# A change to a kernel

A Trainium2 kernel in raw Bass. Each change is traced through the code before it is run; then its result is given, and at the end why.

## The inputs

The reference program's inputs, by name, type and shape:

~~~text
x: float32 [2, 512, 1024]
ctx_4096: float32 [2, 1024, 1024]
L0_xattn_x1_scale: float32 [1]
L0_xattn_x1_zp: float32 [1]
L0_xattn_x2_scale: float32 [1]
L0_xattn_x2_zp: float32 [1]
L0_ffn_gate_w: float32 [1025, 3]
L0_ffn_gate_b: float32 [3]
L0_ffn_w1: float32 [3, 1024, 1024]
L0_ffn_b1: float32 [3, 1024]
L0_ffn_w2: float32 [3, 1024, 1024]
L0_ffn_b2: float32 [3, 1024]
~~~

## The kernel

This version passes the check below. Parts that the changes do not touch are left out, as marked.

~~~python
from contextlib import ExitStack
import struct
import concourse.bass as bass
from concourse import mybir
B, S, D = 2, 512, 1024
KC = 1024
P = 128
NE = 3
TOP_K = 2
VISION = int(S * 0.3)
LN_EPS = 1e-5
OFF = 1024.0
FILL = struct.unpack("f", struct.pack("I", 0x64006400))[0]
TT = S // P
KT = D // P
H = D // 2
# ... lines 17 to 43 left out
def place(order, n):
    for e, items in order.items():
        if n in items:
            return e, items.index(n) + 1
Q1T_BANK = [4, 5, 4, 5, 2, 3, 4, 4]
CONST_BANK = 7
GATE_BANK = 6
ATT_BANK = [[0, 2, 4, 6], [2, 6, 0, 2]]
COL_BANK = [6, 4]
ROW_BANK = [7, 5]
B1T_BANK = 5
HT_BANK = [[0, 0, 0, 0], [2, 4, 4, 4]]
LOGIT_BANK = 5
TURN_BANK = [0, 4]
# ... lines 58 to 62 left out
PRODUCTS = [(0, X_BANK, True, 0, 0),
            (1, Y_BANK, True, 0, 0),
            (0, X_BANK, False, 0, 1),
            (2, Z_BANK, True, 2, 1),
            (1, X_BANK, False, 2, 1),
# ... lines 68 to 76 stand in the diff
    x_v = x.rearrange("b (t p) d -> (b t) p d", p=P)
    out_v = out.rearrange("b (t p) d -> (b t) p d", p=P)
    ctx_v = ctx_in.rearrange("b (k p) n -> (b k) p n", p=P)
    w1_v = w1.rearrange("e (k p) n -> p (e k) n", p=P)
    w2_v = w2.rearrange("e (k p) n -> p (e k) n", p=P)
    b1_v = b1.rearrange("e (f p) -> (e f) p", p=P)
    with ExitStack() as st:
# ... lines 84 to 92 left out
        def sem(name):
            return st.enter_context(nc.semaphore(name))
# ... lines 95 to 101 left out
        raw = sb("raw", [P, RAW, D], F32)
        xres = sb("xres", [P, B * TT, D], F32)
        hT_hi = sb("hT_hi", [P, KT, S], F32R)
        hT_lo = sb("hT_lo", [P, KT, S], F32R)
        act_at = at[0]
        act_f = sb("act_f", [P, KT, S], F32)
        a_hi, a_lo = [], []
        for i in range(3):
            a_hi.append(sb(f"a_hi{i}", [P, TT, 2 * P], F32R))
# ... lines 111 to 117 stand in the diff
        q1T = []
        for b in range(B):
            q1T.append(sb(f"q1T{b}", [P, KT, S], F16, o)); o += KT * S * 2
        q1 = sb("q1", [P, 2, D], F16, o); o += 2 * D * 2
        q1c = q1[:].bitcast(U8).rearrange("p k (n two) -> p k n two", two=2)[:, :, :, 0]
        term_cols = sb("term_cols", [P, H], F32R, o); o += H * 4
        term_rows = sb("term_rows", [P, S], F32R, o); o += S * 4
        full_cols = sb("full_cols", [P, H], F32, o); o += H * 4
        full_rows = sb("full_rows", [P, S], F32, o); o += S * 4
        gwn = sb("gwn", [KT, P * NE], F32, o); o += P * NE * 4
        b1n = sb("b1n", [NE * KT, P], F32, o); o += P * 4
# ... lines 129 to 131 left out
        h_junk = sb("h_junk", [P, D], F32, w_slot[0])
# ... lines 133 to 146 left out
        pick_logit = sb("pick_logit", [8, 4], F32)
# ... lines 148 to 155 left out
        h_rstd = sb("h_rstd", [P, B * TT], F32)
# ... lines 157 to 164 left out
        gbias = sb("gbias", [P, NE], F32)
        lg = sb("lg", [P, NE, TT], F32)
        ex = sb("ex", [P, NE, TT], F32)
        sc = sb("sc", [P, NE, TT], F32)
        sel = sb("sel", [P, 8, TT], F32)
# ... lines 170 to 174 left out
        dot = sb("dot", [P, NE, TT], F32)
        ps = st.enter_context(nc.psum_tensor("ps", [P, 8, 512], F32))
        x_in = [sem(f"x_in{i}") for i in range(B * TT)]
# ... lines 178 to 187 left out
        dots_done = sem("dots_done")
# ... lines 189 to 191 left out
        b2_in = sem("b2_in")
# ... lines 193 to 199 left out
        h_rstd_ready = sem("h_rstd_ready")
# ... lines 201 to 213 left out
        hT_ps = sem("hT_ps")
# ... lines 215 to 219 left out
        ratio_read = sem("ratio_read")
        logitT_ps = sem("logitT_ps")
        logitT_ready = sem("logitT_ready")
        logit_ps = sem("logit_ps")
        exp_in = sem("exp_in")
        exp_ready = sem("exp_ready")
# ... lines 226 to 246 left out
        y2_done = sem("y2_done")
        b2_used = sem("b2_used")
        out_done = [sem(f"out_done{b}") for b in range(B)]
# ... lines 250 to 264 left out
        def store_results(eng, b):
            for i in (1, 4, 5, 6):
                _, _, _, first, half = PRODUCTS[i]
                for j in range(2):
                    eng.wait_ge(y2_done, 2 * NP * (TOP_K * b + TOP_K - 1) + 2 * i + j + 1)
# ... lines 270 to 272 left out
        def _(sp):
            def load_x(i):
                sp.dma_start(xres[:, i, :], x_v[i]).then_inc(x_in[i], 16)
            def load_ctx(c):
                if c >= RAW:
                    wait_codes(sp, c - RAW)
                sp.dma_start(raw[:, c % RAW, :], ctx_v[c]).then_inc(raw_in[c % RAW], 16)
            def load_quarter(p, r, v, rows, half):
                for c in range(2):
                    slot = 2 * r + c
                    sp.dma_start(raw[:, slot, :].rearrange("p (k n) -> p k n", k=2),
                                 v[:, bass.ds(rows + 2 * c, 2), half * H:(half + 1) * H]
                                 ).then_inc(raw_in[slot], 16)
            def load_w1(p, q, e):
                if p == 0:
                    for slot in (2 * q, 2 * q + 1):
                        wait_codes(sp, RAW + slot)
                else:
                    last = (7, 8, 9, 10)[q]
                    sp.wait_ge(w_lo_ready, 2 * (QUARTERS * (p - 1) + last) + 2)
                load_quarter(p, q, w1_v, e * KT + 4 * (q % 2), q // 2)
            def load_w2(p, q, e):
# ... lines 295 to 300 stand in the diff
            load_x(3)
            load_ctx(0)
            load_ctx(1)
# ... lines 304 to 321 left out
            sp.dma_start(gate_rows[:], gate_w[0:D, :].rearrange("(a d) e -> a (d e)", a=1).to_broadcast([P, D * NE])
                         ).then_inc(rows_in, 16)
            for p in range(PAIRS):
                sp.wait_ge(sel_ready, p + 1)
# ... lines 326 to 340 stand in the diff
            for b in range(B):
                sp.wait_ge(out_done[b], 16 * 2 * TT)
        @block.gpsimd
        def _(pool):
            G = nc.gpsimd
            steps = [0]
            def then(ins):
                steps[0] += 1
                ins.then_inc(pool_step, 1)
                pool.wait_ge(pool_step, steps[0])
# ... lines 351 to 365 left out
            def x_rstd(i, n):
                cols = slice(i, i + n)
# ... lines 368 to 371 left out
            def h_power(i):
                col = slice(i, i + 1)
                pool.wait_ge(h_stats_ready, i + 1)
                then(G.tensor_scalar(h_var[:, col], mvh[:, col, 1], LN_EPS, None, ALU.add))
                then(G.tensor_tensor(h_rstd[:, col], h_var[:, col], neg_half[:, 0:1], ALU.pow))
            def h_offset(i):
                col = slice(i, i + 1)
                G.tensor_scalar(h_shift[:, col], mvh[:, i, 0:1], h_rstd[:, col], -1.0, ALU.mult, ALU.mult
                                ).then_inc(h_rstd_ready, 1)
# ... lines 381 to 383 left out
            def quant_ctx(c):
# ... lines 385 to 387 left out
                G.tensor_scalar(ctxc[c // KT][:, c % KT, :], raw[:, c % RAW, :], inv2, qp[:, 3:4],
                                ALU.mult, ALU.add).then_inc(ctx_quant["pool"], 1)
            def quant_x(i):
# ... lines 391 to 394 left out
                G.tensor_scalar(q1c[:, i % 2, :], xres[:, i, :], q1_scale[:, i:i + 1], q1_bias[:, i:i + 1],
                                ALU.mult, ALU.add).then_inc(q1_ready["pool"], 1)
            def second_h_tile(t):
                i = TT + t
                if t == 0:
                    pool.wait_ge(b2_used, TOP_K * TT)
                else:
                    pool.wait_ge(hT_ps, i)
                pool.wait_ge(h_rstd_ready, i + 1)
                G.tensor_scalar(b2row[:], xres[:, i, :], h_rstd[:, i:i + 1], h_shift[:, i:i + 1],
                                ALU.mult, ALU.add).then_inc(h_ready["pool"], 1)
            def h_tile(t):
                if t >= 2:
                    pool.wait_ge(hT_ps, t - 1)
                pool.wait_ge(h_rstd_ready, t + 1)
                G.tensor_scalar(hbuf[:, t % 2, :], xres[:, t, :], h_rstd[:, t:t + 1], h_shift[:, t:t + 1],
                                ALU.mult, ALU.add).then_inc(h_ready["pool"], 1)
# ... lines 412 to 428 left out
            h_power(0)
            h_offset(0)
# ... lines 431 to 433 left out
            h_power(1)
            h_offset(1)
            h_tile(1)
            h_power(2)
            h_offset(2)
            h_tile(2)
            h_power(3)
            h_offset(3)
# ... lines 442 to 450 stand in the diff
                                accum_op=ALU.add).then_inc(done, 16)
            def t3_sum(p):
                for slot in (2, 3, 4, 5):
# ... lines 454 to 460 left out
                pool.wait_ge(t2_in, 32 * p + 32)
                pool.wait_ge(w_lo_ready, 2 * (QUARTERS * p + 5) + 2)
                add_regions(10, 6, t4_in)
# ... lines 464 to 469 stand in the diff
            second_h_tile(1)
            t4_sum(1)
            second_h_tile(2)
            second_h_tile(3)
            for p in range(TOP_K, PAIRS):
# ... lines 475 to 478 left out
        def _(act):
# ... lines 480 to 493 left out
            def h_tile(t):
                if t >= 2:
                    act.wait_ge(hT_ps, t - 1)
                act.wait_ge(h_rstd_ready, t + 1)
# ... lines 498 to 528 left out
            def sum_h(b, t):
                i = b * TT + t
                act.wait_ge(h_rstd_ready, i + 1)
                if i:
                    act.wait_ge(abs_ready, i)
                if i == TT:
                    act.wait_ge(y2_done, 2 * NP - 2)
                junk = ps[:, Z_BANK:Z_BANK + 2, :].rearrange("p a n -> p (a n)") if b else h_junk[:]
                nc.scalar.activation(junk, xres[:, i, :], ACT.Abs,
                                     bias=h_shift[:, i:i + 1], scale=h_rstd[:, i:i + 1],
                                     accum_out=absum[:, i:i + 1]).then_inc(abs_ready, 1)
            def split_h(b, t):
                i = b * TT + t
                act.wait_ge(hT_ps, i + 1)
                if b:
                    act.wait_ge(g1_done, TOP_K * KT)
                for c in range(2):
                    nc.scalar.activation(hT_hi[:, 4 * c:4 * c + 4, t * P:(t + 1) * P],
                                         ps[:, HT_BANK[b][t] + c, :].rearrange("p (k s) -> p k s", k=4),
                                         ACT.Copy).then_inc(hT_hi_ready, 1)
# ... lines 549 to 562 stand in the diff
                    act.wait_ge(g2_done, 2 * NP * (p - 1) + 2 * (q + 4))
                elif p == 0 and q == 0:
                    act.wait_ge(abs_ready, TT)
                elif p == 0 and q in (2, 3):
                    act.wait_ge(attn_done, B * TT)
# ... lines 568 to 571 left out
                elif q > 7:
                    act.wait_ge(g2_done, 2 * NP * p + 2 * (q - 7))
# ... lines 574 to 583 left out
                nc.scalar.activation(w_hi[n % SLOTS][:, 2 * c:2 * c + 2, :], region(q)[:, 2 * c:2 * c + 2, :],
                                     ACT.Copy).then_inc(w_hi_ready, 1)
# ... lines 586 to 588 left out
            def s1_hi(p, k):
                act.wait_ge(s1_ready, TT * p + k + 1)
                nc.scalar.activation(a_hi[2][:, k, :], act_f[:, k, 2 * P:4 * P], ACT.Copy).then_inc(s1_hi_ready, 1)
            def late_hi(p, j):
                act.wait_ge(g2_done, 2 * NP * p + 2 * (j + 1))
# ... lines 594 to 605 left out
                nc.scalar.activation(dst[:], src, ACT.Copy).then_inc(late_hi_ready, 1)
            with nc.allow_non_contiguous_dma(reason="small operands"):
                for i, a in enumerate((s1, z1, s2, z2)):
                    act.dma_start(small[:, i:i + 1], a.rearrange("(a e) -> a e", a=1)).then_inc(scales_in, 16)
                act.dma_start(small[:, 4:4 + NE], gate_w[D:D + 1, :]).then_inc(small_in, 16)
                act.dma_start(small[:, 4 + NE:4 + 2 * NE], gate_b.rearrange("(a e) -> a e", a=1)
                              ).then_inc(small_in, 16)
                act.dma_start(gwn[:], gate_w[0:D, :].rearrange("(k p) e -> k (p e)", p=P)).then_inc(small_in, 16)
# ... lines 614 to 635 left out
            sum_h(0, 2)
            quant_ctx(15)
            split_h(0, 2)
# ... lines 639 to 647 stand in the diff
            w_hi_chunk(0, 1)
            w_hi_chunk(1, 0)
            w_hi_chunk(1, 1)
            act.wait_ge(b1T_ready, 1)
            for p in range(PAIRS):
                b, s = p // TOP_K, p % TOP_K
                e = act.value_load(expert[0:1, p:p + 1], min_val=0, max_val=NE - 1)
                for ee in range(NE):
                    with act.If(e == ee):
                        nc.scalar.preload_act_table(EXPERT_ACT[ee])
                        for f in range(KT):
# ... lines 659 to 664 left out
                            nc.scalar.activation(act_f[:, f, :], ps[:, G1_BANK + f % 2, :], EXPERT_ACT[ee],
                                                 bias=bias)
                            if f == 0 and p == 0:
                                act.wait_ge(hT_ps, TT)
                            if f == TT and p == 0:
                                act.wait_ge(attn_done, B * TT)
                            nc.scalar.activation(a_hi[f // TT][:, f % TT, :], ps[:, G1_BANK + f % 2, 0:2 * P],
# ... lines 672 to 674 left out
                            if p == 0 and f == 2:
                                pass
# ... lines 677 to 683 left out
                                w_hi_quarter(QUARTERS * p + 5)
                            if p == 1 and 1 <= f <= TT:
                                sum_h(1, f - 1)
# ... lines 687 to 692 stand in the diff
                    split_h(1, 1)
                w_hi_quarter(q + 7)
# ... lines 695 to 701 stand in the diff
                late_hi(p, 3)
                if p == 1:
                    split_h(1, 3)
# ... lines 705 to 709 left out
        def _(dve):
            steps = [0]
            def then(ins):
                steps[0] += 1
                ins.then_inc(dve_step, 1)
                dve.wait_ge(dve_step, steps[0])
            V = nc.vector
            stats_order = []
            def tile_stats(i, src, mv, done):
# ... lines 719 to 721 left out
                for c in range(2):
                    last = V.bn_stats(bn[:, n, c, :], src[:, c * H:(c + 1) * H])
# ... lines 724 to 729 left out
            def h_stats(i):
                dve.wait_ge(x1_ready, i + 1)
                tile_stats(i, xres[:, i, :], mvh, h_stats_ready)
# ... lines 733 to 735 left out
            def quant_ctx(c):
# ... lines 737 to 739 left out
                V.tensor_scalar(ctxc[c // KT][:, c % KT, :], raw[:, c % RAW, :], inv2, qp[:, 3:4],
                                ALU.mult, ALU.add).then_inc(ctx_quant["dve"], 1)
            def quant_x(i):
# ... lines 743 to 746 left out
                V.tensor_scalar(q1c[:, i % 2, :], xres[:, i, :], q1_scale[:, i:i + 1], q1_bias[:, i:i + 1],
                                ALU.mult, ALU.add).then_inc(q1_ready["dve"], 1)
            def h_tile(t):
                if t >= 2:
                    dve.wait_ge(hT_ps, t - 1)
                dve.wait_ge(h_rstd_ready, t + 1)
                V.tensor_scalar(hbuf[:, t % 2, :], xres[:, t, :], h_rstd[:, t:t + 1], h_shift[:, t:t + 1],
                                ALU.mult, ALU.add).then_inc(h_ready["dve"], 1)
            def load_q1T(i):
                dve.wait_ge(q1T_ps, i + 1)
                dve.wait_ge(off1_ready, 1)
                V.tensor_scalar(q1T[i // TT][:, :, i % TT * P:(i % TT + 1) * P],
                                ps[:, Q1T_BANK[i], :].bitcast(F16).rearrange("p (k s) -> p k s", k=KT),
                                off1, None, ALU.add).then_inc(q1T_ready["dve"], 1)
            def split_row_term(b):
                dve.wait_ge(row_hi, 2 * b + 2)
                V.scalar_tensor_tensor(out=term_rows[:], in0=term_rows[:].bitcast(F32), scalar=lo_sign[:, 3:4],
                                       in1=full_rows[:], op0=ALU.mult, op1=ALU.add).then_inc(row_term_ready, 1)
            def split_col_term(b):
                dve.wait_ge(col_hi, 2 * b + 2)
                V.scalar_tensor_tensor(out=term_cols[:], in0=term_cols[:].bitcast(F32), scalar=lo_sign[:, 1:2],
                                       in1=full_cols[:], op0=ALU.mult, op1=ALU.add).then_inc(col_term_ready, 1)
            def attn_add(b, t):
                i = b * TT + t
                dve.wait_ge(attn_done, i + 1)
                for c in range(2):
                    xt = xres[:, i, c * H:(c + 1) * H]
                    last = V.scalar_tensor_tensor(out=xt, in0=ps[:, ATT_BANK[b][t] + c, :], scalar=s12, in1=xt,
                                                  op0=ALU.mult, op1=ALU.add)
                last.then_inc(x1_ready, 1)
            def h_lo(b, t):
                i = b * TT + t
                for c in range(2):
                    dve.wait_ge(hT_hi_ready, 2 * i + c + 1)
                    V.tensor_tensor(hT_lo[:, 4 * c:4 * c + 4, t * P:(t + 1) * P],
                                    ps[:, HT_BANK[b][t] + c, :].rearrange("p (k s) -> p k s", k=4),
                                    hT_hi[:, 4 * c:4 * c + 4, t * P:(t + 1) * P].bitcast(F32),
                                    ALU.subtract).then_inc(hT_lo_ready, 1)
# ... lines 785 to 789 left out
            def router_bias(b):
# ... lines 791 to 793 left out
                V.tensor_reduce(vts[:], ps[:, RATIO_BANK[b], 0:2 * TT].rearrange("p (a t) -> p a t", a=2),
                                AX.X, ALU.add).then_inc(ratio_read, 1)
                dve.wait_ge(ratio_read, b + 1)
                then(V.tensor_scalar(ratio[:, 0:1], vts[:, 0:1], 1.0 / (VISION * D), 1e-8, ALU.mult, ALU.add))
                then(V.reciprocal(ratio[:, 1:2], ratio[:, 0:1]))
                then(V.tensor_scalar(ratio[:, 2:3], vts[:, 1:2], 1.0 / ((S - VISION) * D), ratio[:, 1:2],
# ... lines 800 to 814 stand in the diff
                                       op0=ALU.subtract, op1=ALU.mult, accum_out=dot[:, e, t:t + 1]
# ... lines 816 to 854 stand in the diff
                                       op0=ALU.add, op1=ALU.mult)
                then(V.scalar_tensor_tensor(out=one(5), in0=one(3), scalar=2.0, in1=one(2),
                                            op0=ALU.mult, op1=ALU.max))
                then(V.tensor_tensor(one(6), one(4), one(5), ALU.add))
# ... lines 859 to 864 stand in the diff
                then(V.tensor_tensor(e, d, ex[:, 2, :], ALU.add))
                V.tensor_tensor(mid, mid, c, ALU.max)
                then(V.reciprocal(f, e))
                V.tensor_tensor(top, top, f, ALU.mult)
                then(V.tensor_tensor(mid, mid, f, ALU.mult))
                then(V.tensor_tensor(a, top, mid, ALU.add))
                then(V.tensor_scalar(c, a, 1e-8, None, ALU.add))
                then(V.reciprocal(a, c))
                V.tensor_tensor(gate[:, 8 * b:8 * b + 4], top, a, ALU.mult)
                then(V.tensor_tensor(gate[:, 8 * b + 4:8 * b + 8], mid, a, ALU.mult))
                then(V.tensor_scalar(minus_gate[:, 8 * b:8 * b + 8], gate[:, 8 * b:8 * b + 8], -1.0, None, ALU.mult))
            def w_lo_chunk(n, c):
                dve.wait_ge(w_hi_ready, 2 * n + c + 1)
                V.tensor_tensor(w_lo[n % SLOTS][:, 2 * c:2 * c + 2, :], region(n % QUARTERS)[:, 2 * c:2 * c + 2, :],
                                w_hi[n % SLOTS][:, 2 * c:2 * c + 2, :].bitcast(F32), ALU.subtract
                                ).then_inc(w_lo_ready, 1)
            def w_lo_quarter(n):
                for c in range(2):
                    w_lo_chunk(n, c)
            def t1_sum(p):
                dve.wait_ge(t4_in, 32 * p + 32)
                dve.wait_ge(w_lo_ready, 2 * (QUARTERS * p + 6) + 2)
                V.tensor_tensor(region(7), region(6), region(9), ALU.subtract).then_inc(t1_ready, 1)
            def a_lo_block(p, f):
                V.tensor_tensor(a_lo[f // TT][:, f % TT, :], act_f[:, f, 0:2 * P],
                                a_hi[f // TT][:, f % TT, :].bitcast(F32), ALU.subtract).then_inc(a_lo_ready, 1)
            def s3_sum(p, k):
                dve.wait_ge(a_lo_ready, KT * p + k + 1)
                V.tensor_tensor(act_f[:, k, 0:2 * P], act_f[:, k, 0:2 * P], act_f[:, k, 2 * P:4 * P],
                                ALU.subtract).then_inc(s3_ready, 1)
            def s1_sum(p, k):
                dve.wait_ge(s3_ready, TT * p + k + 1)
                V.tensor_tensor(act_f[:, k, 2 * P:4 * P], act_f[:, TT + k, 2 * P:4 * P], act_f[:, k, 2 * P:4 * P],
                                ALU.subtract).then_inc(s1_ready, 1)
            def s1_lo(p, k):
                dve.wait_ge(s1_hi_ready, TT * p + k + 1)
                V.tensor_tensor(a_lo[2][:, k, :], act_f[:, k, 2 * P:4 * P], a_hi[2][:, k, :].bitcast(F32),
                                ALU.subtract).then_inc(s1_lo_ready, 1)
            def s2_sum(p, k):
                dve.wait_ge(s1_lo_ready, TT * p + k + 1)
                V.scalar_tensor_tensor(out=act_f[:, k, 2 * P:4 * P], in0=act_f[:, TT + k, 2 * P:4 * P], scalar=-1.0,
                                       in1=act_f[:, k, 0:2 * P], op0=ALU.mult, op1=ALU.subtract
                                       ).then_inc(s2_ready, 1)
            def s4_sum(p, k):
                dve.wait_ge(s2_ready, TT * p + k + 1)
                dve.wait_ge(a_lo_ready, KT * p + TT + k + 1)
                V.scalar_tensor_tensor(out=act_f[:, TT + k, 0:2 * P], in0=act_f[:, TT + k, 0:2 * P], scalar=-1.0,
                                       in1=act_f[:, k, 2 * P:4 * P], op0=ALU.mult, op1=ALU.subtract
                                       ).then_inc(s4_ready, 1)
            def late_lo(p, j):
                slot, f, c = ((0, 0, 2 * P), (1, 0, 0), (0, TT, 0), (2, TT, 2 * P))[j]
                dve.wait_ge(late_hi_ready, 4 * p + j + 1)
                V.tensor_tensor(a_lo[slot][:], act_f[:, f:f + TT, c:c + 2 * P], a_hi[slot][:].bitcast(F32),
                                ALU.subtract).then_inc(late_lo_ready, 1)
# ... lines 919 to 925 stand in the diff
            def result(p, i):
# ... lines 927 to 934 stand in the diff
                    t = first + j
                    xt = xres[:, p // TOP_K * TT + t, half * H:(half + 1) * H]
                    signed = (gate, minus_gate)[half]
                    V.scalar_tensor_tensor(out=xt, in0=ps[:, bank + j, :], scalar=signed[:, p * TT + t:p * TT + t + 1],
                                           in1=xt, op0=ALU.mult, op1=ALU.add).then_inc(y2_done, 1)
            def x_constant():
                dve.wait_ge(scales_ps, 1)
                then(V.tensor_copy(qp[:], ps[:, CONST_BANK, 0:4]))
                V.reciprocal(inv1, qp[:, 0:1]).then_inc(inv1_ready, 1)
                dve.wait_ge(inv1_ready, 1)
            def x_offset():
                then(V.tensor_copy(code1[:, 0:1], qp[:, 1:2]))
                then(V.tensor_copy(mid1, code1[:, 0:1]))
                V.tensor_tensor(d1, mid1, qp[:, 1:2], ALU.subtract)
                V.tensor_scalar(off1, mid1, -1.0, -OFF, ALU.mult, ALU.add).then_inc(off1_ready, 1)
# ... lines 950 to 952 left out
            def q1_scales(i, n):
                cols = slice(i, i + n)
                dve.wait_ge(q1_rstd_ready, i + n)
                then(V.tensor_scalar(q1_scale[:, cols], q1_rstd[:, cols], inv1, None, ALU.mult))
                for j in range(i, i + n):
                    ins = V.scalar_tensor_tensor(out=q1_bias[:, j:j + 1], in0=mvx[:, j, 0:1],
# ... lines 959 to 961 left out
            def term_constants():
# ... lines 963 to 977 left out
                V.scalar_tensor_tensor(out=row_bias, in0=is_row, scalar=cd, in1=is_col,
                                       op0=ALU.mult, op1=ALU.add).then_inc(terms_ready, 1)
# ... lines 980 to 1012 left out
            h_stats(0)
            attn_add(0, 1)
            attn_add(0, 2)
            h_stats(1)
            attn_add(0, 3)
            h_lo(0, 0)
            h_stats(2)
            h_stats(3)
# ... lines 1021 to 1024 left out
            q1_scales(6, 2)
            quant_x(7)
            tokens_abs(0)
            h_lo(0, 3)
# ... lines 1029 to 1035 stand in the diff
            attn_add(1, 0)
            attn_add(1, 1)
            w_lo_chunk(0, 0)
            w_lo_chunk(0, 1)
# ... lines 1040 to 1053 stand in the diff
                    a_lo_block(p, f)
                    if f < TT:
                        s3_sum(p, f)
                    else:
                        s1_sum(p, k)
                        if k:
# ... lines 1060 to 1091 stand in the diff
                        w_lo_quarter(q + 5)
                    if p == 1 and f == TT:
# ... lines 1094 to 1106 stand in the diff
                    h_lo(1, 0)
                    h_lo(1, 1)
                result(p, 1)
                w_lo_quarter(q + 7)
                late_lo(p, 1)
                w_lo_quarter(q + 8)
# ... lines 1113 to 1118 left out
                w_lo_quarter(q + 9)
# ... lines 1120 to 1122 left out
                    h_lo(1, 3)
                w_lo_quarter(q + 10)
                result(p, 5)
                if p + 1 < PAIRS:
# ... lines 1127 to 1134 stand in the diff
        def _(pe):
            T = nc.tensor
            def transpose_q1(i):
# ... lines 1138 to 1147 left out
                bank = ps[:, Q1T_BANK[i], :].bitcast(F16)
                for k in range(KT):
                    last = T.transpose(bank[:, k * P:(k + 1) * P], q1[:, i % 2, k * P:(k + 1) * P], ident_b[:])
                last.then_inc(q1T_ps, 1)
            waited = set()
            def wait_ctx(b, k):
                c = b * KT + k
                if c not in waited:
                    waited.add(c)
                    wait_codes(pe, c)
            def wait_attn_bank(b, t):
# ... lines 1159 to 1169 left out
                elif (b, t) == (1, 2):
                    pe.wait_ge(hT_lo_ready, 2 * TT)
                    pe.wait_ge(ratio_read, 1)
                    pe.wait_ge(exp_in, 1)
                elif (b, t) == (1, 3):
                    pe.wait_ge(x1_ready, TT + 1)
            def row_sums(b):
                for t in range(TT):
                    wait_q1T(pe, b * TT + t)
                if b:
                    pe.wait_ge(logitT_ready, 1)
                for k in range(KT):
                    for c in range(2):
                        q = 32 * (2 * c + k % 2)
                        last = T.matmul(ps[q:q + 32, ROW_BANK[b], :], ones_b[:, 0:32], q1T[b][:, k, :],
                                        start=k < 2, stop=k >= KT - 2)
                last.then_inc(rowsum_ps, 1)
            def column_sums(b, k):
                if k == 0:
                    if b:
                        wait_q1T(pe, B * TT - 1)
                    else:
                        pe.wait_ge(gw_ready, 1)
                for i in (k, k + 1):
                    wait_ctx(b, i)
                    for c in range(2):
                        q = 32 * (2 * c + i % 2)
                        last = T.matmul(ps[q:q + 32, COL_BANK[b], :], ones_b[:, 0:32],
                                        ctxq[b][:, i, c * H:(c + 1) * H], start=i < 2, stop=i >= KT - 2)
                if k == KT - 2:
                    last.then_inc(colsum_ps, 1)
# ... lines 1201 to 1208 left out
            def add_terms(b, t):
                pe.wait_ge(row_term_ready, b + 1)
                pe.wait_ge(col_term_ready, b + 1)
                for c in range(2):
                    rows = slice(64 * c, 64 * c + 64)
                    last = T.matmul(ps[:, ATT_BANK[b][t] + c, :], term_rows[rows, t * P:(t + 1) * P],
                                    term_cols[rows, :], start=False, stop=True)
                last.then_inc(attn_done, 1)
            def transpose_h(b, t):
# ... lines 1218 to 1224 left out
                for c in range(2):
# ... lines 1226 to 1229 left out
                    if i == TT:
                        pe.wait_ge(abs_ready, B * TT)
                    elif i == TT + 1:
                        pe.wait_ge(act_ready, TOP_K * KT)
                    elif i > TT + 1:
                        pe.wait_ge(hT_lo_ready, 2 * i)
                    for k in range(4):
                        last = T.transpose(ps[:, HT_BANK[b][t] + c, k * P:(k + 1) * P],
                                           h[:, (4 * c + k) * P:(4 * c + k + 1) * P], ident[:])
                last.then_inc(hT_ps, 1)
            def gate_product(b, t):
                if b == 0 and t == 0:
                    pe.wait_ge(b1T_ready, 1)
                    pe.wait_ge(gw_ready, 1)
                pe.wait_ge(hT_lo_ready, 2 * (b * TT + t) + 2)
                tok = slice(t * P, (t + 1) * P)
                n = 0
                for k in range(KT):
                    for h in (hT_hi, hT_lo):
# ... lines 1249 to 1256 stand in the diff
                    pe.wait_ge(y2_done, 2 * NP)
                else:
# ... lines 1259 to 1271 stand in the diff
                gate_rows = gwn[:].rearrange("k (p e) -> k e p", e=NE)
                for e in range(NE):
                    last = T.transpose(ps[:, GATE_BANK, 8 + KT * e:8 + KT * (e + 1)], gate_rows[:, e, :],
                                       ident[0:KT, 0:KT])
                last.then_inc(gate_ps, 1)
            def turn_bias():
                pe.wait_ge(x1_ready, 3)
                T.transpose(ps[:, B1T_BANK, 0:NE * KT], b1n[:], ident[0:NE * KT, 0:NE * KT]).then_inc(b1T_ps, 1)
            pe.wait_ge(const_ready, 7)
            pe.wait_ge(scales_in, 16 * 4)
            T.matmul(ps[:, CONST_BANK, 0:4], ones[0:1, :], small[0:1, 0:4], start=True, stop=True
# ... lines 1283 to 1342 left out
            codes_product(1, 0, 2)
            gate_product(0, 0)
            codes_product(1, 0, 3)
# ... lines 1346 to 1363 stand in the diff
            column_sums(1, 4)
            column_sums(1, 6)
            codes_product(1, 2, 0)
# ... lines 1367 to 1385 left out
            def product(p, i, j):
# ... lines 1387 to 1389 left out
                for k in range(TT):
# ... lines 1391 to 1396 left out
                    for a, v in ((a_hi, w_hi), (a_hi, w_lo), (a_lo, w_hi)):
                        last = T.matmul(ps[:, bank + j, :], a[slot][:, k, tok], v[w][:, k, :],
# ... lines 1399 to 1401 left out
                last.then_inc(g2_done, 1)
            for p in range(PAIRS):
                for f in range(KT):
# ... lines 1405 to 1409 left out
                    elif p == 0 and f == 2:
                        pass
                    elif p == 0 and f == 3:
                        pass
# ... lines 1414 to 1417 left out
                    if p == TOP_K and f == 0:
                        pe.wait_ge(hT_lo_ready, 2 * B * TT)
# ... lines 1420 to 1422 left out
                    fs = slice(f % TT * P, (f % TT + 1) * P)
                    for k in range(KT):
# ... lines 1425 to 1427 left out
                        for w, h in ((w_hi, hT_hi), (w_hi, hT_lo), (w_lo, hT_hi)):
                            last = T.matmul(ps[:, G1_BANK + f % 2, :], w[q % SLOTS][:, k % TT, fs], h[:, k, :],
                                            start=n == 0, stop=n == 3 * KT - 1)
# ... lines 1431 to 1438 stand in the diff
                        pe.wait_ge(x1_ready, TT + 3)
                    elif i == 1 and p == 1:
                        pe.wait_ge(ratio_read, B)
# ... lines 1442 to 1451 left out
                    for j in range(2):
                        read = NP * p + (-1, -6, 0, -2, 2, 3, 4)[i]
                        if read >= 0:
                            pe.wait_ge(y2_done, 2 * read + j + 1)
# ... lines 1456 to 1480 left out
~~~

## The check

Each version is built for the chip and then run in the instruction-level simulator with its race detector on. The run must end, and the outputs must be finite and agree with the reference within bounds. A version can fail by a data race, a semaphore race, a deadlock, NaN or inf, wrong values, a read of memory that it has not written, or a refusal by the build. The simulator fills memory that was never written with NaN and refuses most reads of bytes that still belong to an earlier tile.

## Change 1, to the kernel above

~~~diff
--- before.py
+++ after.py
@@ -68,9 +68,10 @@
             (0, Z_BANK, False, 0, 1),
             (2, X_BANK, False, 2, 0)]
 NP = len(PRODUCTS)
-EARLY_DOTS = 3
+DOTS_BEFORE = [NE * (TT - 1), NE * TT, NE * (2 * TT - 1)]
 SLOTS = 4
 QUARTERS = 4 + NP
+FIRST, OTHERS = slice(0, 1), slice(1, TT)
 REGION = [0, 1, 2, 3, 0, 3, 0, 0, 1, 2, 3]
 EXPERT_ACT = [ACT.Tanh, ACT.Gelu, ACT.Silu]
 def build(nc, x, ctx_in, s1, z1, s2, z2, gate_w, gate_b, w1, b1, w2, b2, out):
@@ -111,7 +112,7 @@
             a_lo.append(sb(f"a_lo{i}", [P, TT, 2 * P], F32R))
         hbuf = sb("hbuf", [P, 2, D], F32, act_at + KT * D * 2)
         b2row = sb("b2row", [P, D], F32)
-        lgT = b2row[0:8, 0:S]
+        lgT = b2row[0:8, 0:P]
         ctxq = [sb(f"ctxq{b}", [P, KT, D], F16, act_at + b * (KT * D * 2 + 2 * D * 4)) for b in range(B)]
         ctxc = [ctxq[b][:].bitcast(U8).rearrange("p k (n two) -> p k n two", two=2)[:, :, :, 0] for b in range(B)]
         o = w_slot[1]
@@ -295,6 +296,12 @@
                 sp.wait_ge(w_lo_ready, 2 * (QUARTERS * p + q) + 2)
                 block_row, half = ((0, 0), (0, 1), (1, 1), (1, 0))[q]
                 load_quarter(p, q, w2_v, e * KT + 4 * block_row, half)
+            def load_b2(p, e):
+                if p:
+                    sp.wait_ge(b2_used, TT * p)
+                if p == TOP_K:
+                    sp.wait_ge(hT_ps, B * TT)
+                sp.dma_start(b2row[:], b2[bass.ds(e, 1), :].to_broadcast([P, D])).then_inc(b2_in, 16)
             load_x(0)
             load_x(1)
             load_x(2)
@@ -326,15 +333,14 @@
                 e = sp.value_load(expert[0:1, p:p + 1], min_val=0, max_val=NE - 1)
                 load_w1(p, 0, e)
                 load_w1(p, 1, e)
-                if p:
-                    sp.wait_ge(b2_used, TT * p)
-                if p == TOP_K:
-                    sp.wait_ge(hT_ps, B * TT)
-                sp.dma_start(b2row[:], b2[bass.ds(e, 1), :].to_broadcast([P, D])).then_inc(b2_in, 16)
+                if p % TOP_K == 0:
+                    load_b2(p, e)
                 load_w1(p, 2, e)
                 load_w1(p, 3, e)
                 for q in range(4):
                     load_w2(p, q, e)
+                if p % TOP_K:
+                    load_b2(p, e)
                 if p == TOP_K:
                     store_results(sp, 0)
             store_results(sp, 1)
@@ -442,9 +448,6 @@
             h_tile(3)
             x_rstd(6, 2)
             quant_x(6)
-            for t in range(TT):
-                h_power(TT + t)
-                h_offset(TT + t)
             def add_regions(into, other, done):
                 for c in range(2):
                     G.dma_start(region(into)[:, 2 * c:2 * c + 2, :], region(other)[:, 2 * c:2 * c + 2, :],
@@ -464,6 +467,9 @@
             t3_sum(0)
             t2_sum(0)
             t4_sum(0)
+            for t in range(TT):
+                h_power(TT + t)
+                h_offset(TT + t)
             t3_sum(1)
             second_h_tile(0)
             t2_sum(1)
@@ -549,14 +555,12 @@
             def load_bias():
                 act.wait_ge(b1T_ps, 1)
                 nc.scalar.activation(b1T[:], ps[:, B1T_BANK, 0:NE * KT], ACT.Copy).then_inc(b1T_ready, 1)
-            def gate_logits(b):
-                act.wait_ge(logitT_ps, b + 1)
-                if b:
-                    act.wait_ge(logit_ps, b)
-                nc.scalar.activation(lgT, ps[0:8, LOGIT_BANK, :], ACT.Copy).then_inc(logitT_ready, 1)
-            def gate_exp(b):
-                act.wait_ge(exp_in, b + 1)
-                nc.scalar.activation(ex[:], lg[:], ACT.Exp).then_inc(exp_ready, 1)
+            def gate_logits():
+                act.wait_ge(logitT_ps, 1)
+                nc.scalar.activation(lgT, ps[0:8, LOGIT_BANK, 0:P], ACT.Copy).then_inc(logitT_ready, 1)
+            def gate_exp(b, cols, n):
+                act.wait_ge(exp_in, n)
+                nc.scalar.activation(ex[:, :, cols], lg[:, :, cols], ACT.Exp).then_inc(exp_ready, 1)
             def w_hi_chunk(n, c):
                 p, q = n // QUARTERS, n % QUARTERS
                 if p > 0 and q < 4:
@@ -639,9 +643,9 @@
             quant_ctx(14)
             sum_h(0, 3)
             split_h(0, 3)
-            gate_logits(0)
+            gate_logits()
             load_q1T(7)
-            gate_exp(0)
+            gate_exp(0, FIRST, 1)
             row_term(1)
             col_term(1)
             w_hi_chunk(0, 0)
@@ -687,6 +691,8 @@
                 q = QUARTERS * p
                 s1_hi(p, 3)
                 w_hi_quarter(q + 6)
+                if s == 0:
+                    gate_exp(b, OTHERS, 2 + 2 * b)
                 late_hi(p, 0)
                 if p == 1:
                     split_h(1, 0)
@@ -695,7 +701,7 @@
                 late_hi(p, 1)
                 w_hi_quarter(q + 8)
                 if p == 1:
-                    gate_exp(1)
+                    gate_exp(1, FIRST, 3)
                     split_h(1, 2)
                 late_hi(p, 2)
                 w_hi_quarter(q + 9)
@@ -800,15 +806,15 @@
                                      ALU.mult, ALU.mult))
                 then(V.scalar_tensor_tensor(out=gbias[:], in0=gw_last, scalar=ratio[:, 2:3], in1=gb,
                                             op0=ALU.mult, op1=ALU.add))
-            def gate_dot(n):
-                t, e = n // NE, n % NE
-                i = TT + t
+            def gate_dot(b, t, e):
+                i = b * TT + t
+                n = NE * (i - 1) + e
                 dve.wait_ge(h_stats_ready, i + 1)
                 dve.wait_ge(rows_in, 16)
                 if n:
                     dve.wait_ge(dots_done, n)
-                if n == EARLY_DOTS:
-                    dve.wait_ge(y2_done, 2 * NP)
+                if n in DOTS_BEFORE:
+                    dve.wait_ge(y2_done, 2 * NP * (DOTS_BEFORE.index(n) + 1))
                 V.scalar_tensor_tensor(out=ps[:, X_BANK:X_BANK + 2, :].rearrange("p a n -> p (a n)"),
                                        in0=xres[:, i, :], scalar=mvh[:, i, 0:1],
                                        in1=gate_rows[:].rearrange("p (d e) -> p e d", e=NE)[:, e, :],
@@ -816,39 +822,43 @@
                                        ).then_inc(dots_done, 1)
             def turned_scores():
                 dve.wait_ge(logit_ps, 1)
-                lps = ps[:, TURN_BANK[0], 0:4 * TT].rearrange("p (t e) -> p e t", e=4)
+                lps = ps[:, TURN_BANK[0], 0:4]
                 for e in range(NE):
-                    last = V.tensor_scalar(sc[:, e, :], lps[:, e, :], gbias[:, e:e + 1], None, ALU.add)
+                    last = V.tensor_scalar(sc[:, e, FIRST], lps[:, e:e + 1], gbias[:, e:e + 1], None, ALU.add)
                 then(last)
-            def dot_scores():
-                dve.wait_ge(dots_done, NE * TT)
-                dve.wait_ge(h_rstd_ready, B * TT)
+            def dot_scores(b, cols):
+                first, end = b * TT + cols.start, b * TT + cols.stop
+                dve.wait_ge(dots_done, NE * (end - 1))
+                dve.wait_ge(h_rstd_ready, end)
                 for e in range(NE):
-                    last = V.tensor_tensor(dot[:, e, :], dot[:, e, :], h_rstd[:, TT:B * TT], ALU.mult)
+                    last = V.tensor_tensor(dot[:, e, cols], dot[:, e, cols], h_rstd[:, first:end], ALU.mult)
                 then(last)
                 for e in range(NE):
-                    last = V.tensor_scalar(sc[:, e, :], dot[:, e, :], gbias[:, e:e + 1], None, ALU.add)
+                    last = V.tensor_scalar(sc[:, e, cols], dot[:, e, cols], gbias[:, e:e + 1], None, ALU.add)
                 then(last)
-            def score_steps():
-                top, a = sel[:, 0, :], sel[:, 3, :]
-                then(V.tensor_tensor(a, sc[:, 0, :], sc[:, 1, :], ALU.max))
-                then(V.tensor_tensor(top, a, sc[:, 2, :], ALU.max))
+            def score_steps(cols):
+                top, a = sel[:, 0, cols], sel[:, 3, cols]
+                then(V.tensor_tensor(a, sc[:, 0, cols], sc[:, 1, cols], ALU.max))
+                then(V.tensor_tensor(top, a, sc[:, 2, cols], ALU.max))
                 for e in range(NE):
-                    last = V.tensor_tensor(lg[:, e, :], sc[:, e, :], top, ALU.subtract)
+                    last = V.tensor_tensor(lg[:, e, cols], sc[:, e, cols], top, ALU.subtract)
                 last.then_inc(exp_in, 1)
+            def rank(cols, n):
+                top, low, mid, a, c = (sel[:, i, cols] for i in range(5))
+                dve.wait_ge(exp_ready, n)
+                V.tensor_tensor(a, ex[:, 0, cols], ex[:, 1, cols], ALU.max)
+                then(V.tensor_tensor(c, ex[:, 0, cols], ex[:, 1, cols], ALU.min))
+                V.tensor_tensor(low, c, ex[:, 2, cols], ALU.min)
+                then(V.tensor_tensor(top, a, ex[:, 2, cols], ALU.max))
             def choose_experts(b):
-                top, low, mid, a, c = (sel[:, i, :] for i in range(5))
-                dve.wait_ge(exp_ready, b + 1)
-                V.tensor_tensor(a, ex[:, 0, :], ex[:, 1, :], ALU.max)
-                then(V.tensor_tensor(c, ex[:, 0, :], ex[:, 1, :], ALU.min))
-                V.tensor_tensor(low, c, ex[:, 2, :], ALU.min)
-                then(V.tensor_tensor(top, a, ex[:, 2, :], ALU.max))
+                rank(FIRST, 2 * b + 1)
+                top, low = sel[0:1, 0, FIRST], sel[0:1, 1, FIRST]
                 one = lambda i: pick[0:1, i:i + 1]
                 e0 = lambda e: ex[0:1, e, 0:1]
-                V.tensor_tensor(one(0), e0(0), top[0:1, 0:1], ALU.is_lt)
-                V.tensor_tensor(one(1), e0(1), top[0:1, 0:1], ALU.is_lt)
-                V.tensor_tensor(one(2), e0(1), low[0:1, 0:1], ALU.is_le)
-                then(V.tensor_tensor(one(3), e0(2), low[0:1, 0:1], ALU.is_le))
+                V.tensor_tensor(one(0), e0(0), top, ALU.is_lt)
+                V.tensor_tensor(one(1), e0(1), top, ALU.is_lt)
+                V.tensor_tensor(one(2), e0(1), low, ALU.is_le)
+                then(V.tensor_tensor(one(3), e0(2), low, ALU.is_le))
                 V.scalar_tensor_tensor(out=expert[0:1, 2 * b:2 * b + 1], in0=one(1), scalar=1.0, in1=one(0),
                                        op0=ALU.add, op1=ALU.mult).then_inc(sel_ready, 1)
                 V.scalar_tensor_tensor(out=one(4), in0=one(1), scalar=1.0, in1=one(0),
@@ -859,6 +869,7 @@
                 V.tensor_scalar(expert[0:1, 2 * b + 1:2 * b + 2], one(6), -1.0, 3.0, ALU.mult, ALU.add
                                 ).then_inc(sel_ready, 1)
             def gate_values(b):
+                rank(OTHERS, 2 * b + 2)
                 top, _, mid, a, c, d, e, f = (sel[:, i, :] for i in range(8))
                 V.tensor_tensor(mid, a, ex[:, 2, :], ALU.min)
                 then(V.tensor_tensor(d, ex[:, 0, :], ex[:, 1, :], ALU.add))
@@ -919,7 +930,8 @@
             def bias_add(p, t):
                 if t == 0:
                     dve.wait_ge(b2_in, 16 * p + 16)
-                    dve.wait_ge(y2_done, 2 * NP * p)
+                    dve.wait_ge(y2_done, 2 * NP * (p // TOP_K * TOP_K + 1))
+                    dve.wait_ge(b2_used, TT * p)
                 xt = xres[:, p // TOP_K * TT + t, :]
                 V.scalar_tensor_tensor(out=xt, in0=b2row[:], scalar=gate[:, p * TT + t:p * TT + t + 1],
                                        in1=xt, op0=ALU.mult, op1=ALU.add).then_inc(b2_used, 1)
@@ -927,8 +939,10 @@
                 _, bank, _, first, half = PRODUCTS[i]
                 for j in range(2):
                     n = 2 * NP * p + 2 * i + j
-                    if i == 0:
+                    if i == 0 and p % TOP_K:
                         dve.wait_ge(b2_used, TT * p + TT)
+                    elif i == 0:
+                        dve.wait_ge(dots_done, NE * (TT * (p // TOP_K + 1) - 1))
                     elif i in (1, 4, 5):
                         dve.wait_ge(y2_done, n + 1 - 2 * {1: 1, 4: 1, 5: 3}[i])
                     dve.wait_ge(g2_done, n + 1)
@@ -1029,7 +1043,7 @@
             load_q1T(6)
             router_bias(0)
             turned_scores()
-            score_steps()
+            score_steps(FIRST)
             choose_experts(0)
             split_row_term(1)
             split_col_term(1)
@@ -1040,14 +1054,10 @@
             w_lo_chunk(1, 0)
             w_lo_chunk(1, 1)
             attn_add(1, 2)
-            gate_values(0)
             attn_add(1, 3)
             h_stats(4)
             for p in range(PAIRS):
                 q = QUARTERS * p
-                if p == 1:
-                    gate_dot(3)
-                    gate_dot(4)
                 for f in range(KT):
                     k = f - TT
                     dve.wait_ge(act_ready, p * KT + f + 1)
@@ -1060,32 +1070,46 @@
                             s1_lo(p, k - 1)
                             s2_sum(p, k - 1)
                             s4_sum(p, k - 1)
-                    if f == 0:
-                        if p > 0:
-                            w_lo_quarter(q + 3)
-                        else:
-                            pass
+                    if f == 0 and p > 0:
+                        w_lo_quarter(q + 3)
                     elif f == 2 and p == 0:
                         w_lo_quarter(2)
                         w_lo_quarter(3)
-                    if f < TT:
-                        bias_add(p, f)
-                    if p == 0 and f == 0:
-                        h_stats(5)
-                        h_stats(6)
-                    elif p == 0 and f == 1:
-                        h_stats(7)
-                        gate_dot(0)
-                    elif p == 0 and f == 2:
-                        gate_dot(1)
-                        gate_dot(2)
-                    elif p == 1 and f in (0, 1):
-                        gate_dot(5 + f)
-                    elif p == 1 and f == 2:
-                        gate_dot(7)
-                        gate_dot(8)
-                    elif p == 1 and f in (3, 4, 5):
-                        gate_dot(6 + f)
+                    if p == 0:
+                        if f == 0:
+                            gate_dot(0, 1, 0)
+                            gate_dot(0, 1, 1)
+                        elif f == 1:
+                            gate_dot(0, 1, 2)
+                            gate_dot(0, 2, 0)
+                        elif f == 3:
+                            gate_dot(0, 2, 1)
+                            gate_dot(0, 2, 2)
+                        elif f > 3 and f < KT - 1:
+                            gate_dot(0, 3, f - TT)
+                    elif p == TOP_K:
+                        if f == 0:
+                            gate_dot(1, 1, 0)
+                        elif f == 1:
+                            gate_dot(1, 1, 1)
+                            gate_dot(1, 1, 2)
+                        elif f == 2:
+                            gate_dot(1, 2, 0)
+                            gate_dot(1, 2, 1)
+                        elif f == 3:
+                            gate_dot(1, 2, 2)
+                        elif f < KT - 1:
+                            gate_dot(1, 3, f - TT)
+                    elif f < 2:
+                        bias_add(p - 1, 2 * f)
+                        bias_add(p - 1, 2 * f + 1)
+                    elif f in (3, 4):
+                        bias_add(p, 2 * f - 6)
+                        bias_add(p, 2 * f - 5)
+                    if p == 1:
+                        if f < 3:
+                            h_stats(TT + 1 + f)
+                            gate_dot(1, 0, f)
                     if f == 3:
                         w_lo_quarter(q + 4)
                     elif f == 4:
@@ -1094,13 +1118,18 @@
                         tokens_abs(1)
                     elif p == 1 and f == 6:
                         router_bias(1)
-                        dot_scores()
-                        score_steps()
+                        dot_scores(1, FIRST)
+                        score_steps(FIRST)
+                    elif p % TOP_K == 0 and f == 7:
+                        dot_scores(p // TOP_K, OTHERS)
+                        score_steps(OTHERS)
                 s1_lo(p, 3)
                 s2_sum(p, 3)
                 s4_sum(p, 3)
                 w_lo_quarter(q + 6)
                 late_lo(p, 0)
+                if p % TOP_K == 0:
+                    gate_values(p // TOP_K)
                 result(p, 0)
                 t1_sum(p)
                 if p == 1:
@@ -1127,8 +1156,6 @@
                     w_lo_quarter(q + QUARTERS)
                     w_lo_quarter(q + QUARTERS + 1)
                 result(p, 6)
-                if p == 1:
-                    gate_values(1)
                 if p + 1 < PAIRS:
                     w_lo_quarter(q + QUARTERS + 2)
         @block.tensor
@@ -1249,8 +1276,7 @@
                         last = T.matmul(ps[0:8, LOGIT_BANK, tok], gw_parts[:, k, :], h[:, k, tok],
                                         start=n == 0, stop=n == 2 * KT - 1)
                         n += 1
-                if t == TT - 1:
-                    last.then_inc(logitT_ps, 1)
+                last.then_inc(logitT_ps, 1)
             def sum_abs(b):
                 pe.wait_ge(vt_ready, 2 * b + 2)
                 if b:
@@ -1259,13 +1285,10 @@
                     pe.wait_ge(hT_lo_ready, 2 * TT)
                 T.matmul(ps[:, RATIO_BANK[b], 0:2 * TT], ones[:], vt[:].rearrange("p a t -> p (a t)"),
                          start=True, stop=True).then_inc(ratio_ps, 1)
-            def gate_turn(b):
-                pe.wait_ge(logitT_ready, b + 1)
-                pe.wait_ge(ratio_read, b + 1)
-                for t in range(TT):
-                    last = T.matmul(ps[:, TURN_BANK[b], 4 * t:4 * t + 4], lgT[:, t * P:(t + 1) * P], pick_logit[:],
-                                    start=True, stop=True)
-                last.then_inc(logit_ps, 1)
+            def gate_turn():
+                pe.wait_ge(logitT_ready, 1)
+                pe.wait_ge(ratio_read, 1)
+                T.matmul(ps[:, TURN_BANK[0], 0:4], lgT, pick_logit[:], start=True, stop=True).then_inc(logit_ps, 1)
             def turn_gate_weights():
                 pe.wait_ge(small_in, 16 * SMALL)
                 T.matmul(ps[:, GATE_BANK, 0:2 * NE], ones[0:1, :], small[0:1, 4:4 + 2 * NE], start=True, stop=True)
@@ -1346,18 +1369,15 @@
             codes_product(1, 0, 4)
             transpose_h(0, 2)
             codes_product(1, 0, 5)
-            gate_product(0, 1)
             codes_product(1, 0, 7)
             codes_product(1, 1, 7)
             transpose_h(0, 3)
             codes_product(1, 1, 6)
-            gate_product(0, 2)
             transpose_q1(6)
             codes_product(1, 0, 6)
             sum_abs(0)
-            gate_product(0, 3)
             transpose_q1(7)
-            gate_turn(0)
+            gate_turn()
             row_sums(1)
             column_sums(1, 0)
             column_sums(1, 2)
@@ -1431,8 +1451,8 @@
                             n += 1
                     last.then_inc(g1_done, 1)
                 for i in range(NP):
-                    if i == 0 and p < TOP_K:
-                        pe.wait_ge(dots_done, (EARLY_DOTS, NE * TT)[p])
+                    if i == 0 and p < len(DOTS_BEFORE):
+                        pe.wait_ge(dots_done, DOTS_BEFORE[p])
                     if i == 0 and p == 0:
                         pe.wait_ge(x1_ready, TT + 2)
                     elif i == 1 and p == 0:
~~~

### Trace

**Step 1, the hunks in order.**
- Constants: `DOTS_BEFORE` = [9, 12, 21] with NE=3, TT=4; `FIRST`=0:1, `OTHERS`=1:4.
- `lgT` shrinks to [8,128] of `b2row`.
- SP: `load_b2` moves after `load_w2` for odd p (`b2row`, `b2_in`, `b2_used`).
- Pool: `h_power/h_offset` of tiles 4..7 move behind `t4_sum(0)`.
- ACT: `gate_logits` handles one block; `gate_exp` runs on column parts (`exp_in`, `exp_ready`, `lg`, `ex`).
- DVE: dots now cover tiles 1..7 (`dot`, X banks, `dots_done`); scores, rank and choose are split by columns; `bias_add` and `gate_values` move; `result(p,0)` gets new waits.
- PE: `gate_product(0,1..3)` go; `gate_turn` makes one matmul; the wait on `dots_done` covers p=0..2.

**Step 2, dot counts.** `n = NE * (i - 1) + e`.
- p=0: f=0 gives n=0,1; f=1 gives 2,3; f=3 gives 4,5; f=4,5,6 give 6,7,8. Nine in all, and PE waits 9.
- p=1: f=0,1,2 give i=4, n=9,10,11. PE waits 12. At n=9 DVE waits y2_done 14, which `result(0,6)` supplied earlier.
- p=2: f=0: 12; f=1: 13,14; f=2: 15,16; f=3: 17; f=4..6: 18,19,20. PE waits 21. At n=12 the wait is y2_done 28, all of p=1.

The numbers are consecutive, so each `dots_done >= n` is met by the dot before it.

**Step 3, X banks.** `X_BANK` is left out. The passing wait `x1_ready, TT + 2` before product 0 fits `ATT_BANK[1][1]` = 6. Does the earlier first dot, now at f=0, clash there? `attn_add(1,1)`, the reader of 6 and 7, precedes it in DVE order with DVE's own wait on `a_lo_ready` in `s3_sum(0, 0)` between them, and its PE writer had raised attn_done. The banks stay closed to PE until `pe.wait_ge(dots_done, DOTS_BEFORE[p])`. The p=1 transposes use 2 and 4, and `sum_h` junk uses Z. No collision is visible.

**Step 4, statistics and Pool.** `h_stats(4)` stands before the loop; 5, 6, 7 are now at p=1, f=0,1,2. Pool waits for h_stats_ready 8 before `t3_sum(1)`. Could DVE need Pool's p=1 sums before f=2? It performs a_lo blocks, s3 sums, w_lo(14), bias adds, dots and statistics, none fed by those sums. ACT `sum_h(1,0)` at f=1 needs h_rstd_ready 5, from tile 4; `sum_h(1,1)` at f=2 needs tile 5 (DVE f=0); `sum_h(1,3)` at f=4 needs tile 7 (DVE f=2). DVE at f needs only act_ready through f, which ACT raises before its `sum_h`. `tokens_abs(1)` at f=4 follows them all. No cycle.

**Step 5, b2row.**
- `load_b2(0)` overwrites `lgT`: SP first has sel_ready 1, which DVE raises after waiting `logit_ps` 1, so the PE read is complete.
- p=1: bias_add(0,0..3) at f=0,1 wait b2_in 16 and bring b2_used to 4. SP waits 4 and w_lo quarters up to 14 (DVE f=0), then loads. bias_add(1,*) at f=3,4 wait b2_in 32.
- b2_used 8 then frees `second_h_tile(0)`; `load_b2(2)` waits 8 and hT_ps 8.
- p=3: adds for p=2 wait b2_in 48; `load_b2(3)` waits b2_used 12; the last adds wait 64.

Each load waits for the adds that use the previous row, so no later DMA can meet an earlier threshold.

**Step 6, xres ordering.** `result(0,0)` writes batch 0 first: it waits dots_done 9, so the dots have read it. `bias_add(0,0)` waits y2_done 14. `bias_add(1,0)` waits b2_used 4, closing its read of tile 0 after the preceding add. `result(1,0)` waits b2_used 8. For batch 1 the numbers are 21, 42, 12, 16. Is `second_h_tile(3)` reading batch 1 ordered before `result(2,0)`? PE takes h_ready before its transpose, and later g2_done reaches DVE; that chain orders it. The stores wait on p=1 and p=3 results, after all bias adds.

**Step 7, exponentials.** exp_in: 1 (before the loop), 2 (p=0, f=7), 3 (p=1, f=6), 4 (p=2, f=7). ACT waits 1, 2, 3, 4 in order. `rank` waits 1, 2, 3, 4 likewise. ACT's wait for 2 stands after `s1_hi(p,3)`, which needs `s1_sum(p,3)`; DVE issues that at f=7 just before scoring. DVE's next dependence, `late_lo(p,0)`, comes after both. `gate_values(0)` wants exp_ready 2, raised before `late_hi(p,0)`. This terminates.

**Step 8, columns.** Is column 0 intact at `gate_values`? `OTHERS` touches only 1:4 of `sel`, `ex`, `lg`, `sc`. The batch 1 `FIRST` pass begins at p=1, f=6, after `gate_values(0)`; batch 1 `OTHERS` comes at p=2, before `gate_values(1)`. gbias for batch 0 lasts until p=1, f=6. `dot_scores(0, OTHERS)` uses h_rstd 1:4 with dots_done 9; `(1, FIRST)` uses 4:5 with 12; `(1, OTHERS)` 5:8 with 21. The expert choice reads partition 0, column 0, covered by FIRST. Gates precede `result(0,0)` and `result(2,0)`.

**Step 9, removed PE waits.** The removed products waited hT_lo_ready 4, 6, 8. `gate_turn` writes bank 0, which held `transpose_h(0,3)`. Does anything still order it? `sum_abs(0)` precedes it and keeps `pe.wait_ge(hT_lo_ready, 2 * TT)`. That also covers G1's reads of hT_hi/hT_lo. `transpose_h(0,3)` came after a wait for only 4, so the removed waits never protected tile 2; its own waits are left out. `transpose_q1(6)` on bank 4: the kept `gate_product(0,0)` waits hT_lo_ready 2, which DVE raises after `attn_add(0,3)`, beyond the readers of bank 4. Its remaining waits are left out.

**Step 10, logits.** `gate_product(0,0)` alone increments logitT_ps to 1 and writes columns 0:128 of bank 5, exactly what ACT reads. `row_sums(1)` still waits logitT_ready 1 before writing bank 5. `codes_product(1,2,*)` has exp_in 1 protecting the turned scores. The matmul takes lgT [8,128] and pick_logit [8,4], output [128,4], fitting.

**Step 11, lifetimes and legality.** `gate_rows` is now read to p=2, f=6. Its allocation is left out; it already had to live through p=1, when every expert buffer is in use. The new operands start at partition 0, dots write fp32 PSUM, and [P,1] tensors suit DVE. No allocation grows.

**Step 12, weighing.** No fault was found. The riskiest access is `gate_turn` into bank 0, closed by `pe.wait_ge(hT_lo_ready, 2 * TT)` in `sum_abs(0)`; next is the b2row reload, closed by `sp.wait_ge(b2_used, TT * p)`. The forecast is a pass, with doubt left for unprinted bank waits.

Verdict before the run: it passes the check (chance of passing: 84 in 100).

### Result

The version passed the check.

## Why change 1 passed

A near version deadlocked:

~~~text
DeadlockException: Deadlock detected!
simulate(): machine quiescent with 54 timeline(s) still parked — deadlock:
  core 0 I-2105: parked on SemWait { wait: SyncWait { sync_type: semaphore, id: 170, ant_name: Some("exp_ready"), wait_mode: sem_ge_imm, wait_value: Some(2), wait_reg: None }, receive_overhead_ns: 7 }
  core 0 I-238: parked on SemWait { wait: SyncWait { sync_type: semaphore, id: 175, ant_name: Some("w_lo_ready"), wait_mode: sem_ge_imm, wait_value: Some(6), wait_reg: None }, receive_overhead_ns: 0 }
[cut]
~~~

From that version to this one:

~~~diff
--- before.py
+++ after.py
@@ -1055,5 +1055,4 @@
             w_lo_chunk(1, 1)
             attn_add(1, 2)
-            gate_values(0)
             attn_add(1, 3)
             h_stats(4)
@@ -1090,9 +1089,15 @@
                             gate_dot(0, 3, f - TT)
                     elif p == TOP_K:
-                        if f < 3:
-                            gate_dot(1, 1, f)
-                        if f in (1, 2, 3):
-                            gate_dot(1, 2, f - 1)
-                        elif f > 3 and f < KT - 1:
+                        if f == 0:
+                            gate_dot(1, 1, 0)
+                        elif f == 1:
+                            gate_dot(1, 1, 1)
+                            gate_dot(1, 1, 2)
+                        elif f == 2:
+                            gate_dot(1, 2, 0)
+                            gate_dot(1, 2, 1)
+                        elif f == 3:
+                            gate_dot(1, 2, 2)
+                        elif f < KT - 1:
                             gate_dot(1, 3, f - TT)
                     elif f < 2:
~~~

Splitting the exponentials makes `gate_values(0)` depend on work inside the expert loop. Its `rank(OTHERS, 2 * b + 2)` waits `exp_ready` 2. ACT gives that only after `exp_in` 2, which DVE raises in `score_steps(OTHERS)` at p=0, f=7. The passing version calls `gate_values` after that f loop. ACT's `gate_exp(b, OTHERS, 2 + 2 * b)` needs `s1_hi(p, 3)`, whose `s1_sum(p, 3)` DVE issued before scoring, so nothing circles.

The near version kept `gate_values(0)` before the loop. DVE waits in program order for a value that only its own later instruction can cause; the message shows `exp_ready` parked at 2. The other line, `w_lo_ready` 6, is likely SP in `load_w2(0, 2)`. The four `w_lo_chunk` calls gave 4, and `w_lo_quarter(2)` lies beyond the stuck wait. In the old kernel one exponential over all columns ran before the loop, so the early call was safe.

The other hunk repairs a second cycle, not run. At p=2, f=1 the near version issued n=13 and then `gate_dot(1, 2, 0)`, n=15. That waits `dots_done` 15 with only 14 reached, and n=14 comes later on DVE. The printed order is consecutive.

The rule, a wait behind which its own producer stands never ends, comes from the code and the message.

On a chip. No chip run of this version is shown, and a pass in the simulator leaves that open.

The trace in hindsight. The forecast was right. Step 7 decided it, with step 2 closing the dot order: 9, 12 and 21 recount correctly. Step 7 is false in "DVE's next dependence, `late_lo(p, 0)`": the next wait on ACT is `s1_hi_ready`, 4p + 4, in `s1_lo(p, 3)`, then `w_hi_ready` in `w_lo_quarter(q + 6)`. ACT raises both before `gate_exp`, so its conclusion holds. Step 4 is too narrow in "DVE at f needs only act_ready through f": at p=1, f=0 `w_lo_quarter(q + 3)` also waits `w_hi_ready` for quarter 14, and the bias adds wait `b2_in`; the ACT line that raises the former is left out.

Steps 3, 4, 9 and 11 lean on left-out lines: the value of `X_BANK`, where `act_ready` is raised, the bank waits of the transposes, and where `gate_rows` lies. The pass settles these for the simulator only.

To carry over. When one score or exponential pass is split and part of it moves into a later loop, check that every consumer on the same engine comes after the instruction that starts that part. Where each step waits for its own index on a counter that only these steps raise, by one each, list the indices in issue order and require them to be consecutive.
